# A change to a kernel

A Trainium2 kernel in raw Bass. Each change is traced through the code before it is run; then its result is given, and at the end why.

## The inputs

From the reference program:

~~~python
kernel_name = 'mk_dlrm_tower_d1_rec_r8_ce9ed8'
~~~

The reference program's inputs, by name, type and shape:

~~~text
dense_ctx: float32 [1024, 16]
ids: int32 [1024, 39]
tbl_0: float32 [1250, 16]
tbl_1: float32 [12500, 16]
tbl_2: float32 [12500, 16]
tbl_3: float32 [125000, 16]
tbl_4: float32 [1000, 16]
tbl_5: float32 [1000, 16]
tbl_6: float32 [12500, 16]
tbl_7: float32 [12500, 16]
tbl_8: float32 [125000, 16]
tbl_9: float32 [1000, 16]
tbl_10: float32 [1250, 16]
tbl_11: float32 [1000, 16]
tbl_12: float32 [1000, 16]
tbl_13: float32 [1250, 16]
tbl_14: float32 [125000, 16]
tbl_15: float32 [1250, 16]
tbl_16: float32 [125000, 16]
tbl_17: float32 [1000, 16]
tbl_18: float32 [1000, 16]
tbl_19: float32 [125000, 16]
tbl_20: float32 [12500, 16]
tbl_21: float32 [125000, 16]
tbl_22: float32 [12500, 16]
tbl_23: float32 [12500, 16]
tbl_24: float32 [1250, 16]
tbl_25: float32 [1250, 16]
tbl_26: float32 [12500, 16]
tbl_27: float32 [125000, 16]
tbl_28: float32 [1000, 16]
tbl_29: float32 [125000, 16]
tbl_30: float32 [1250, 16]
tbl_31: float32 [1250, 16]
tbl_32: float32 [125000, 16]
tbl_33: float32 [1250, 16]
tbl_34: float32 [1250, 16]
tbl_35: float32 [12500, 16]
tbl_36: float32 [125000, 16]
tbl_37: float32 [12500, 16]
tbl_38: float32 [12500, 16]
W_top1: float32 [400, 512]
b_top1: float32 [512]
W_top2: float32 [512, 256]
b_top2: float32 [256]
W_top3: float32 [256, 1]
L0_rec_W0: float32 [128, 1521]
L0_rec_b0: float32 [128]
L0_rec_W1: float32 [128, 4992]
L0_rec_b1: float32 [128]
L0_rec_W2: float32 [128, 4992]
L0_rec_b2: float32 [128]
~~~

## The kernel

This version passes the check below.

~~~python
from contextlib import ExitStack
import concourse.bass as bass
from concourse import mybir
P = 128
B, F, D, H = 1024, 39, 16, 128
TILES = B // P
GB = P // D
GPT = P // GB
SHIFTS = (F + 1) // 2
WRAP = F + SHIFTS - 1
SPK = P // F
KR = SPK * F
KT = -(-SHIFTS // SPK)
KLAST = (SHIFTS - (KT - 1) * SPK) * F
QG = 4
QUARTERS = GPT // QG
QC = QG * P
LAYOUTS = SHIFTS + SPK
NDENSE, N1, N2 = 16, 512, 256
FJ = F + 1
JC = 4
CHUNKS = -(-F // JC)
DVE_CHUNKS = [1, 3, 5, 7]
ACT_CHUNKS = [0, 2, 4, 6, 8, 9]
DC, AC = len(DVE_CHUNKS), len(ACT_CHUNKS)
ACT_BANKS = 3
SLOTS = 4
STEPS = DC * JC
POOL_STEPS = AC - 1
PARTS = 2 + JC
PAIR = 2
PPT = GPT // PAIR
ZLEAD, XLEAD = 4, 3
L0_PLACES = [(0, 3), (0, 4), (0, 6), (0, 8), (0, 9), (1, 0), (1, 1)]
X_ONE_PLACES = [(7, 1), (7, 8), (8, 5), (9, 1)]
X_F_PLACES = [(7, 1), (8, 0), (8, 4), (9, 1)]
EARLY = 21
GATHER_PLACES = [1, 3, 5]
XT = 6
F32 = mybir.dt.float32
F32R = mybir.dt.float32r
I32 = mybir.dt.int32
ALU = mybir.AluOpType
ACT = mybir.ActivationFunctionType
AX_X = mybir.AxisListType.X
def wait(eng, sem, t, per_tile, n):
    if isinstance(t, int) and t * per_tile + n <= 0:
        return
    eng.wait_ge(sem, t * per_tile + n)
def chunk_j(c):
    return range(JC * c, min(JC * c + JC, F))
def dlrm_cin_kernel(nc, tables, ids, dense_t, w0a, w0b, b0, w1_t, b1, w2_t, b2,
                    wt1, bt1, wt2, bt2, wt3, identity, row_mask, out):
    ctx = ExitStack()
    with ctx:
        def sb(name, shape, dt=F32):
            return ctx.enter_context(nc.sbuf_tensor(name, shape, dt))
        def pb(name):
            return ctx.enter_context(nc.psum_tensor(name, [P, 512], F32))
        def sem(name):
            return ctx.enter_context(nc.semaphore(name))
        w1_hi = sb("w1_hi", [P, F * H], F32R)
        w1_lo = sb("w1_lo", [P, F * H], F32R)
        w2 = sb("w2", [P, F, H])
        w0_hi = sb("w0_hi", [KR, KT, H], F32R)
        w0_lo = sb("w0_lo", [KR, KT, H], F32R)
        wt1_z = sb("wt1_z", [P, 3, N1])
        wt1_dense = sb("wt1_dense", [NDENSE, N1])
        wt2_sb = sb("wt2_sb", [P, N1 // P, N2])
        wt3_sb = sb("wt3_sb", [P, N2 // P])
        bt1_sb = sb("bt1_sb", [P, N1 // P])
        bt2_sb = sb("bt2_sb", [P, N2 // P])
        b0_sb = sb("b0_sb", [P, 1])
        b0_16 = sb("b0_16", [P, 1])
        b1_rows = sb("b1_rows", [P, H])
        b2_sb = sb("b2_sb", [P, 1])
        b2_16 = sb("b2_16", [P, 1])
        ident = sb("ident", [P, P])
        mask = sb("mask", [P, GB])
        dense = sb("dense", [NDENSE, B])
        ids_tile = sb("ids_tile", [P, F], I32)
        emb = sb("emb", [P, WRAP * D])
        x_f = sb("x_f", [P, P, D])
        x_bd = sb("x_bd", [P, GPT, F])
        x_now = sb("x_now", [P, 4, FJ])
        x_same = sb("x_same", [P, 2, QC])
        x_shift = sb("x_shift", [P, 2, KT, QC])
        z = sb("z", [P, KT, P])
        z_hi = sb("z_hi", [P, 2, KT, PAIR * P], F32R)
        z_lo = sb("z_lo", [P, 2, KT, PAIR * P], F32R)
        x1_hi = sb("x1_hi", [P, 4 * P], F32R)
        x1_lo = sb("x1_lo", [P, 4 * P], F32R)
        scaled = sb("scaled", [P, SLOTS, JC * H])
        w0_two = scaled[0:KR, :, :].rearrange("p s n -> p (s n)")[:, 0:2 * KT * H].rearrange(
            "p (a k h) -> p a k h", a=2, k=KT)
        parts = sb("parts", [P, 2, PARTS, H])
        x2 = sb("x2", [P, 2, H])
        x_diag = sb("x_diag", [P, 2, GB, FJ])
        g_sb = sb("g_sb", [P, FJ, P])
        w1_raw = g_sb[:, 0:F, :].rearrange("k j h -> k (j h)")
        res0 = sb("res0", [P, P])
        z_top = sb("z_top", [P, 3, P])
        h1 = sb("h1", [P, N1 // P, P])
        h2 = sb("h2", [P, N2 // P, P])
        y_sb = x_f[64:65, 0:P // D, :].rearrange("p b d -> p (b d)")
        y_act = [pb(f"y_act{n}") for n in range(ACT_BANKS)]
        y_dve = [pb("y_dve0"), pb("y_dve1")]
        cin0 = pb("cin0")[:, 0:PAIR * P]
        g_ps = pb("g_ps")
        misc = pb("misc")
        s_ids = sem("ids_loaded")
        s_gather = sem("gathered")
        s_w1 = sem("w1_loaded")
        s_w0 = sem("w0_loaded")
        s_w2 = sem("w2_loaded")
        s_const = sem("consts_loaded")
        s_top = sem("top_loaded")
        s_ones = sem("ones_set")
        s_w1hi = sem("w1_hi_made")
        s_w1lo = sem("w1_lo_made")
        s_w0sum = sem("w0_summed")
        s_w0hi = sem("w0_hi_made")
        s_w0lo = sem("w0_lo_made")
        s_zhi = sem("z_hi_made")
        s_zlo = sem("z_lo_made")
        s_bias = sem("biases_made")
        s_xt = sem("x_transposed")
        s_xf = sem("x_f_written")
        s_xbd = sem("x_bd_written")
        s_z = sem("z_made")
        s_now = sem("x_now_made")
        s_wrap = sem("emb_wrapped")
        s_lay = [sem("x_laid_out_even"), sem("x_laid_out_odd")]
        s_cin0 = sem("cin0_summed")
        s_x1hi = sem("x1_hi_made")
        s_x1lo = sem("x1_lo_made")
        s_res0 = sem("res0_made")
        s_yact = sem("y_for_act")
        s_ydve = sem("y_for_dve")
        s_scaled = sem("scaled")
        s_steps = sem("dve_steps")
        s_pool = sem("pool_steps")
        s_x2 = sem("x2_made")
        s_diag = sem("x_diag_made")
        s_g = sem("g_summed")
        s_gc = sem("g_written")
        s_cin2 = sem("cin2_summed")
        s_ztop0 = sem("z_top0_made")
        s_ztop1 = sem("z_top1_made")
        s_ztop2 = sem("z_top2_made")
        s_h1p = sem("h1_summed")
        s_h1 = sem("h1_made")
        s_h2p = sem("h2_summed")
        s_h2 = sem("h2_made")
        s_yp = sem("y_summed")
        s_y = sem("y_made")
        s_out = sem("y_stored")
        block = ctx.enter_context(nc.Block())
        def tiles(eng, body):
            body(0, True, False)
            with eng.Fori(1, TILES - 1) as t:
                body(t, False, False)
            body(TILES - 1, False, True)
        @block.sync
        def _(sp):
            def load_ids(t, row=None):
                wait(sp, s_gather, t, 16 * F, 0)
                sp.dma_start(ids_tile[:, :], ids[bass.ds(t * P if row is None else row, P), :]).then_inc(s_ids, 16)
            load_ids(0)
            sp.dma_start(ident[:, :], identity).then_inc(s_const, 16)
            sp.dma_start(mask[:, :], row_mask).then_inc(s_const, 16)
            sp.dma_start(b0_sb[:, :], b0).then_inc(s_const, 16)
            sp.dma_start(b2_sb[:, :], b2).then_inc(s_const, 16)
            sp.dma_start(b1_rows[:, :], bass.AP(b1.tensor, 0, [[0, P], [1, H]])).then_inc(s_const, 16)
            sp.dma_start(w0_two[:, 0], w0a).then_inc(s_w0, 16)
            sp.dma_start(w0_two[:, 1], w0b).then_inc(s_w0, 16)
            sp.dma_start(w1_raw, w1_t).then_inc(s_w1, 16)
            sp.dma_start(w2[:, :, :], w2_t).then_inc(s_w2, 16)
            sp.dma_start(wt1_z[:, :, :], wt1[0:3 * H, :].rearrange("(l p) n -> p l n", p=P)).then_inc(s_top, 16)
            sp.dma_start(wt1_dense[:, :], wt1[3 * H:3 * H + NDENSE, :]).then_inc(s_top, 16)
            sp.dma_start(wt2_sb[:, :, :], wt2.rearrange("(l p) n -> p l n", p=P)).then_inc(s_top, 16)
            sp.dma_start(wt3_sb[:, :], wt3).then_inc(s_top, 16)
            sp.dma_start(bt1_sb[:, :], bt1).then_inc(s_top, 16)
            sp.dma_start(bt2_sb[:, :], bt2).then_inc(s_top, 16)
            sp.dma_start(dense[:, :], dense_t).then_inc(s_top, 16)
            def lay_out(t, q):
                wait(sp, s_z, t, GPT, QG * (q - 1))
                if q == 0:
                    wait(sp, s_xf, t, 4, 4)
                cols = x_f[:, :, :].rearrange("f b d -> f (b d)")[:, q * QC:(q + 1) * QC]
                for k in range(SPK):
                    sp.dma_start(x_same[k * F:(k + 1) * F, q % 2, :], cols[0:F, :]).then_inc(s_lay[q % 2], 16)
                for s in range(SHIFTS):
                    row = s % SPK * F
                    sp.dma_start(x_shift[row:row + F, q % 2, s // SPK, :], cols[s:s + F, :]).then_inc(s_lay[q % 2], 16)
            def store(t, row=None):
                wait(sp, s_y, t, 1, 1)
                sp.dma_start(out[:, bass.ds(t * P if row is None else row, P)], y_sb).then_inc(s_out, 16)
            def body(t, first, last):
                ids_row = out_row = None
                if not first and not last:
                    ids_row, out_row = sp.snap((t + 2) * P), sp.snap((t - 1) * P)
                lay_out(t, 2)
                if not first:
                    store(t - 1, out_row)
                lay_out(t, 3)
                if not last:
                    load_ids(t + 2, ids_row)
                    lay_out(t + 1, 0)
                    lay_out(t + 1, 1)
            load_ids(1)
            sp.wait_ge(s_ones, 2)
            lay_out(0, 0)
            lay_out(0, 1)
            tiles(sp, body)
            store(TILES - 1)
            sp.wait_ge(s_out, 16 * TILES)
        @block.gpsimd
        def _(pool):
            def gather(t, fields):
                for f in fields:
                    nc.gpsimd.indirect_dma_start(
                        out=emb[:, f * D:(f + 1) * D], out_offset=None, in_=tables[f],
                        in_offset=bass.IndirectOffsetOnAxis(ap=ids_tile[:, f:f + 1], axis=0),
                    ).then_inc(s_gather, 16)
            def gather_waits(t):
                wait(pool, s_ids, t, 16, 16)
                wait(pool, s_xt, t, XT, -2)
            def add(t, n, out_, a, b):
                wait(pool, s_pool, t, GPT * POOL_STEPS, n)
                nc.gpsimd.tensor_tensor(out_, a, b, ALU.add).then_inc(s_pool, 1)
            def body(t, first, last):
                for i in range(GPT):
                    total = parts[:, i % 2, 2:PARTS, :].rearrange("p s h -> p (s h)")
                    if i == GPT - EARLY // 3 and not last:
                        gather_waits(t + 2)
                    wait(pool, s_x2, t, GPT, i - 1)
                    for m in range(1, AC):
                        wait(pool, s_scaled, t, GPT * AC, AC * i + m + 1)
                        n = len(chunk_j(ACT_CHUNKS[m])) * H
                        slot = (AC * i + m) % SLOTS
                        add(t, POOL_STEPS * i + m - 1, total[:, 0:n],
                            scaled[:, (slot - 1) % SLOTS, :] if m == 1 else total[:, 0:n], scaled[:, slot, 0:n])
                        if m in GATHER_PLACES and not last:
                            n = GATHER_PLACES.index(m)
                            if i < (F - EARLY) // 3:
                                gather(t + 1, [EARLY + 3 * i + n])
                            if i >= GPT - EARLY // 3:
                                gather(t + 2, [3 * (i - GPT + EARLY // 3) + n])
            gather_waits(0)
            gather(0, range(F))
            gather_waits(1)
            gather(1, range(EARLY))
            tiles(pool, body)
        @block.scalar
        def _(act):
            def x_f_copy(t, a):
                wait(act, s_xt, t, XT, a + 1)
                if a == 0:
                    for odd in range(2):
                        wait(act, s_lay[odd], t, 16 * LAYOUTS * QUARTERS // 2, 0)
                nc.scalar.copy(x_f[0:WRAP, :, 4 * a:4 * a + 4].rearrange("f b d -> f d b"),
                               misc[0:WRAP, 0:4 * P].rearrange("f (d b) -> f d b", d=4)).then_inc(s_xf, 1)
            def z_high(t, i):
                wait(act, s_cin0, t, PPT, i // PAIR - 1)
                wait(act, s_z, t, GPT, i + 1)
                c = i % PAIR * P
                nc.scalar.copy(z_hi[0:KR, i // PAIR % 2, :, c:c + P], z[0:KR, :, :]).then_inc(s_zhi, 1)
            def x1_high(t, pair):
                wait(act, s_yact, t, GPT * AC, PAIR * AC * (pair - 1))
                wait(act, s_cin0, t, PPT, pair + 1)
                c = pair % 2 * PAIR * P
                nc.scalar.activation(x1_hi[:, c:c + PAIR * P], cin0, ACT.Identity, bias=b0_sb[:, 0:1]).then_inc(s_x1hi, 1)
            def g_copy(t, i):
                wait(act, s_g, t, GPT, i + 1)
                if i == 0:
                    wait(act, s_cin2, t, 1, 0)
                    wait(act, s_ztop1, t, 1, 0)
                nc.scalar.copy(g_sb[:, :, GB * i:GB * i + GB].rearrange("k j b -> k b j"),
                               g_ps[:, 0:GB * FJ].rearrange("k (b j) -> k b j", b=GB)).then_inc(s_gc, 1)
            def scale(t, i, m):
                c = ACT_CHUNKS[m]
                slot = (AC * i + m) % SLOTS
                wait(act, s_yact, t, GPT * AC, AC * i + m + 1)
                q = AC * i + m - SLOTS
                n = POOL_STEPS * (q // AC) + max(q % AC - 1, 0) + 1
                wait(act, s_pool, t, GPT * POOL_STEPS, n)
                for k, j in enumerate(chunk_j(c)):
                    ins = nc.scalar.activation(scaled[:, slot, k * H:(k + 1) * H],
                                               y_act[(AC * i + m) % ACT_BANKS][:, k * H:(k + 1) * H], ACT.Copy,
                                               scale=x_now[:, i % 4, j:j + 1])
                ins.then_inc(s_scaled, 1)
            def res1_copy(t):
                wait(act, s_gc, t, GPT, GPT)
                wait(act, s_h1p, t, 1, 0)
                nc.scalar.copy(z_top[:, 1, :], g_sb[:, F, :]).then_inc(s_ztop1, 1)
            def res2_copy(t):
                wait(act, s_cin2, t, 1, 1)
                nc.scalar.activation(z_top[:, 2, :], misc[:, 0:P], ACT.Identity, bias=b2_16[:, 0:1]).then_inc(s_ztop2, 1)
            def relu1(t):
                wait(act, s_h1p, t, 1, 1)
                wait(act, s_h2p, t, 1, 0)
                for m in range(N1 // P):
                    ins = nc.scalar.activation(h1[:, m, :], misc[:, m * P:(m + 1) * P], ACT.Relu, bias=bt1_sb[:, m:m + 1])
                ins.then_inc(s_h1, 1)
            def relu2(t):
                wait(act, s_h2p, t, 1, 1)
                wait(act, s_yp, t, 1, 0)
                for m in range(N2 // P):
                    ins = nc.scalar.activation(h2[:, m, :], misc[:, m * P:(m + 1) * P], ACT.Relu, bias=bt2_sb[:, m:m + 1])
                ins.then_inc(s_h2, 1)
            def y_copy(t):
                wait(act, s_yp, t, 1, 1)
                wait(act, s_out, t, 16, 0)
                nc.scalar.copy(y_sb, misc[0:1, 0:P]).then_inc(s_y, 1)
            def body(t, first, last):
                for i in range(GPT):
                    wait(act, s_now, t, GPT, i + 1)
                    for m in range(AC):
                        scale(t, i, m)
                        if m == 0:
                            if i > 1:
                                g_copy(t, i - 2)
                            elif not first:
                                g_copy(t - 1, GPT - 2 + i)
                        if m == 1:
                            if i % PAIR == PAIR - 1 and not (last and i + 1 >= GPT):
                                x1_high(t, (i + 1) // PAIR)
                            if not (last and i + ZLEAD >= GPT):
                                z_high(t, i + ZLEAD)
                        if not last and (i, m) in X_F_PLACES:
                            x_f_copy(t + 1, X_F_PLACES.index((i, m)))
                    if not first:
                        if i == 1:
                            res1_copy(t - 1)
                            res2_copy(t - 1)
                        if i == 2:
                            relu1(t - 1)
                        if i == 3:
                            relu2(t - 1)
                        if i == 4:
                            y_copy(t - 1)
            act.wait_ge(s_w0sum, 1)
            nc.scalar.copy(w0_hi[:, :, :], w0_two[:, 0]).then_inc(s_w0hi, 1)
            act.wait_ge(s_w1, 16)
            nc.scalar.copy(w1_hi[:, :], w1_raw).then_inc(s_w1hi, 1)
            for a in range(4):
                x_f_copy(0, a)
            act.wait_ge(s_const, 80)
            for i in range(ZLEAD):
                z_high(0, i)
            x1_high(0, 0)
            act.wait_ge(s_top, 16 * 7)
            act.wait_ge(s_bias, 2)
            act.wait_ge(s_w1lo, 1)
            act.wait_ge(s_w0lo, 1)
            tiles(act, body)
            g_copy(TILES - 1, GPT - 2)
            g_copy(TILES - 1, GPT - 1)
            res1_copy(TILES - 1)
            res2_copy(TILES - 1)
            relu1(TILES - 1)
            relu2(TILES - 1)
            y_copy(TILES - 1)
        @block.vector
        def _(dve):
            def x_bd_copy(t, half):
                wait(dve, s_xt, t, XT, 5 + half)
                g0 = half * GPT // 2
                wait(dve, s_now, t, GPT, g0 - GPT // 2)
                src = misc[:, 0:GPT // 2 * F].rearrange("p (g f) -> p g f", f=F)
                nc.vector.tensor_copy(x_bd[:, g0:g0 + GPT // 2, :], src).then_inc(s_xbd, 1)
            def wrap(t):
                wait(dve, s_gather, t, 16 * F, 16 * F)
                wait(dve, s_xt, t, XT, -2)
                nc.vector.tensor_copy(emb[:, F * D:WRAP * D], emb[:, 0:(WRAP - F) * D]).then_inc(s_wrap, 1)
            def products(t, i):
                q = i // QG
                wait(dve, s_lay[q % 2], t, 16 * LAYOUTS * QUARTERS // 2, 16 * LAYOUTS * (q // 2 + 1))
                wait(dve, s_zhi, t, GPT, i)
                wait(dve, s_zlo, t, GPT, i)
                cols = slice(i % QG * P, (i % QG + 1) * P)
                nc.vector.tensor_tensor(z[0:KR, :, :], x_same[0:KR, q % 2, cols].unsqueeze(1).broadcast_to([KR, KT, P]),
                                        x_shift[0:KR, q % 2, :, cols], ALU.mult).then_inc(s_z, 1)
            def z_low(t, i):
                wait(dve, s_cin0, t, PPT, i // PAIR - 1)
                wait(dve, s_zhi, t, GPT, i + 1)
                pair, c = i // PAIR % 2, i % PAIR * P
                nc.vector.tensor_tensor(z_lo[0:KR, pair, :, c:c + P], z[0:KR, :, :],
                                        z_hi[0:KR, pair, :, c:c + P].bitcast(F32), ALU.subtract).then_inc(s_zlo, 1)
            def x_now_copy(t, i):
                g = i % GPT
                wait(dve, s_xbd, t, 2, 2 * (i // GPT) + (1 if g < GPT // 2 else 2))
                wait(dve, s_scaled, t, GPT * AC, AC * (i - 3))
                wait(dve, s_steps, t, GPT * STEPS, STEPS * (i - 3))
                wait(dve, s_diag, t, GPT, i - 3)
                nc.vector.tensor_copy(x_now[:, i % 4, 0:F], x_bd[:, g, 0:F]).then_inc(s_now, 1)
            def res0_sum(t, pair):
                if pair % PPT == 0:
                    wait(dve, s_ztop0, t, 1, pair // PPT)
                wait(dve, s_x1hi, t, PPT, pair + 1)
                b = pair % PPT * PAIR * GB
                nc.vector.tensor_reduce(res0[:, b:b + PAIR * GB], cin0.rearrange("h (b d) -> h b d", d=D),
                                        AX_X, ALU.add).then_inc(s_res0, 1)
            def x1_low(t, pair):
                wait(dve, s_x1hi, t, PPT, pair + 1)
                wait(dve, s_yact, t, GPT * AC, PAIR * AC * (pair - 1))
                c = pair % 2 * PAIR * P
                nc.vector.scalar_tensor_tensor(out=x1_lo[:, c:c + PAIR * P], in0=cin0, scalar=b0_sb[:, 0:1],
                                               in1=x1_hi[:, c:c + PAIR * P].bitcast(F32), op0=ALU.add,
                                               op1=ALU.subtract).then_inc(s_x1lo, 1)
            def multiply_add(t, i, m):
                wait(dve, s_ydve, t, GPT * DC, DC * i + m + 1)
                bank = y_dve[(DC * i + m) % 2]
                for k, j in enumerate(chunk_j(DVE_CHUNKS[m])):
                    n = JC * m + k
                    acc = parts[:, i % 2, n % 2, :]
                    y = bank[:, k * H:(k + 1) * H]
                    x = x_now[:, i % 4, j:j + 1]
                    wait(dve, s_steps, t, GPT * STEPS, STEPS * i + n - 1)
                    if n == 0:
                        wait(dve, s_x2, t, GPT, i - 1)
                    if n == 1:
                        ins = nc.vector.tensor_scalar(acc, y, x, None, ALU.mult)
                    else:
                        ins = nc.vector.scalar_tensor_tensor(out=acc, in0=y, scalar=x,
                                                             in1=b1_rows[:, :] if n == 0 else acc,
                                                             op0=ALU.mult, op1=ALU.add)
                    ins.then_inc(s_steps, 1)
            def x2_sum(t, i):
                wait(dve, s_pool, t, GPT * POOL_STEPS, POOL_STEPS * (i + 1))
                wait(dve, s_steps, t, GPT * STEPS, STEPS * (i + 1))
                wait(dve, s_g, t, GPT, i - 1)
                nc.vector.tensor_reduce(x2[:, i % 2, :], parts[:, i % 2, :, :].rearrange("p s h -> p h s"), AX_X,
                                        ALU.add).then_inc(s_x2, 1)
            def x_diagonal(t, i):
                wait(dve, s_g, t, GPT, i - 1)
                nc.vector.tensor_tensor(x_diag[:, i % 2, :, :], mask[:, :].unsqueeze(2).broadcast_to([P, GB, FJ]),
                                        x_now[:, i % 4, :].unsqueeze(1).broadcast_to([P, GB, FJ]),
                                        ALU.mult).then_inc(s_diag, 1)
            def body(t, first, last):
                for i in range(GPT):
                    wait(dve, s_now, t, GPT, i + 1)
                    multiply_add(t, i, 0)
                    if not (last and i + ZLEAD >= GPT):
                        products(t, i + ZLEAD)
                    multiply_add(t, i, 1)
                    if i % PAIR == PAIR - 1 and not (last and i + 1 >= GPT):
                        x1_low(t, (i + 1) // PAIR)
                    multiply_add(t, i, 2)
                    if i > 0:
                        x2_sum(t, i - 1)
                    elif not first:
                        x2_sum(t - 1, GPT - 1)
                    if i == GPT - 1:
                        wait(dve, s_res0, t, PPT, PPT)
                        wait(dve, s_h1p, t, 1, 0)
                        nc.vector.tensor_scalar(z_top[:, 0, :], res0[:, :], b0_16[:, 0:1], None,
                                                ALU.add).then_inc(s_ztop0, 1)
                    if i % PAIR == PAIR - 1 and not (last and i + 1 >= GPT):
                        res0_sum(t, (i + 1) // PAIR)
                    multiply_add(t, i, 3)
                    x_diagonal(t, i)
                    if not (last and i + ZLEAD >= GPT):
                        z_low(t, i + ZLEAD)
                    if not (last and i + XLEAD >= GPT):
                        x_now_copy(t, i + XLEAD)
                    if not last and i in (11, 13):
                        x_bd_copy(t + 1, int(i == 13))
                    if not last and i == 6:
                        wrap(t + 1)
            nc.vector.memset(x_now[:, :, F:FJ], 1.0).then_inc(s_ones, 1)
            nc.vector.memset(x_shift[:, :, KT - 1, :], 0.0).then_inc(s_ones, 1)
            dve.wait_ge(s_const, 80)
            nc.vector.tensor_scalar(b0_16[:, :], b0_sb[:, :], float(D), None, ALU.mult).then_inc(s_bias, 1)
            nc.vector.tensor_scalar(b2_16[:, :], b2_sb[:, :], float(D), None, ALU.mult).then_inc(s_bias, 1)
            dve.wait_ge(s_w0, 32)
            nc.vector.tensor_tensor(w0_two[:, 0], w0_two[:, 0], w0_two[:, 1], ALU.add).then_inc(s_w0sum, 1)
            dve.wait_ge(s_w0hi, 1)
            nc.vector.tensor_tensor(w0_lo[:, :, :], w0_two[:, 0], w0_hi[:, :, :].bitcast(F32),
                                    ALU.subtract).then_inc(s_w0lo, 1)
            dve.wait_ge(s_w1hi, 1)
            nc.vector.tensor_tensor(w1_lo[:, :], w1_raw, w1_hi[:, :].bitcast(F32),
                                    ALU.subtract).then_inc(s_w1lo, 1)
            wrap(0)
            x_bd_copy(0, 0)
            x_bd_copy(0, 1)
            for i in range(ZLEAD):
                products(0, i)
                z_low(0, i)
            for i in range(XLEAD):
                x_now_copy(0, i)
            res0_sum(0, 0)
            x1_low(0, 0)
            dve.wait_ge(s_bias, 2)
            dve.wait_ge(s_ones, 2)
            tiles(dve, body)
            x2_sum(TILES - 1, GPT - 1)
        @block.tensor
        def _(pe):
            def x_one_waits(t, a):
                if a == 0:
                    wait(pe, s_gather, t, 16 * F, 16 * F)
                    wait(pe, s_wrap, t, 1, 1)
                    wait(pe, s_y, t, 1, -1)
                    wait(pe, s_xbd, t, 2, 0)
                else:
                    wait(pe, s_xf, t, 4, a)
            def x_two_waits(t, half):
                wait(pe, s_xf, t, 4, 4)
                if half == 1:
                    wait(pe, s_xbd, t, 2, 1)
            def x_stage_one(t, a):
                for k in range(4):
                    d = 4 * a + k
                    ins = nc.tensor.transpose(misc[0:WRAP, k * P:(k + 1) * P],
                                              emb[:, :].rearrange("p (f d) -> p f d", d=D)[:, :, d], ident[:, :])
                ins.then_inc(s_xt, 1)
            def x_stage_two(t, half):
                for k in range(GPT // 2):
                    g = half * GPT // 2 + k
                    ins = nc.tensor.transpose(misc[:, k * F:(k + 1) * F], x_f[0:F, GB * g:GB * g + GB, :],
                                              ident[0:F, 0:F])
                ins.then_inc(s_xt, 1)
            def layer0(t, pair, k):
                if k == 0:
                    wait(pe, s_zlo, t, GPT, PAIR * pair + PAIR)
                    wait(pe, s_x1lo, t, PPT, pair)
                    wait(pe, s_res0, t, PPT, pair)
                rows = KR if k < KT - 1 else KLAST
                for n, (w, x) in enumerate(((w0_hi, z_hi), (w0_lo, z_hi), (w0_hi, z_lo))):
                    ins = nc.tensor.matmul(cin0, w[0:rows, k, :], x[0:rows, pair % 2, k, :],
                                           start=(k == 0 and n == 0), stop=(k == KT - 1 and n == 2))
                if k == KT - 1:
                    ins.then_inc(s_cin0, 1)
            def layer1_chunk(t, i, c):
                if c == 0:
                    wait(pe, s_x1lo, t, PPT, i // PAIR + 1)
                if c in ACT_CHUNKS:
                    n = AC * i + ACT_CHUNKS.index(c)
                    bank, ready = y_act[n % ACT_BANKS], s_yact
                    wait(pe, s_scaled, t, GPT * AC, n + 1 - ACT_BANKS)
                else:
                    n = DC * i + DVE_CHUNKS.index(c)
                    bank, ready = y_dve[n % 2], s_ydve
                    wait(pe, s_steps, t, GPT * STEPS, JC * (n - 1))
                lo, hi = JC * c * H, min(JC * c + JC, F) * H
                for p, (x, w) in enumerate(((x1_hi, w1_hi), (x1_hi, w1_lo), (x1_lo, w1_hi))):
                    ins = nc.tensor.matmul(bank[:, 0:hi - lo], x[:, i % 4 * P:(i % 4 + 1) * P], w[:, lo:hi], start=(p == 0), stop=(p == 2))
                ins.then_inc(ready, 1)
            def g_matmul(t, i):
                wait(pe, s_x2, t, GPT, i + 1)
                wait(pe, s_gc, t, GPT, i)
                nc.tensor.matmul(g_ps[:, 0:GB * FJ], x2[:, i % 2, :], x_diag[:, i % 2, :, :],
                                 start=True, stop=True).then_inc(s_g, 1)
            def layer2(t, js, last=False):
                for j in js:
                    if j == 0:
                        wait(pe, s_gc, t, GPT, GPT)
                        wait(pe, s_y, t, 1, 0)
                        wait(pe, s_xbd, t, 2, 2 if last else 4)
                    ins = nc.tensor.matmul(misc[:, 0:P], w2[:, j, :], g_sb[:, j, :], start=(j == 0), stop=(j == F - 1))
                    if j == F - 1:
                        ins.then_inc(s_cin2, 1)
            def top1(t, m):
                if m == 0:
                    wait(pe, s_ztop0, t, 1, 1)
                    wait(pe, s_ztop1, t, 1, 1)
                    wait(pe, s_ztop2, t, 1, 1)
                for k in range(3):
                    nc.tensor.matmul(misc[:, m * P:(m + 1) * P], wt1_z[:, k, m * P:(m + 1) * P], z_top[:, k, :],
                                     start=(k == 0), stop=False)
                ins = nc.tensor.matmul(misc[:, m * P:(m + 1) * P], wt1_dense[:, m * P:(m + 1) * P],
                                       dense[:, bass.ds(t * P, P)], start=False, stop=True)
                if m == N1 // P - 1:
                    ins.then_inc(s_h1p, 1)
            def top2(t, m):
                wait(pe, s_h1, t, 1, 1)
                for k in range(N1 // P):
                    ins = nc.tensor.matmul(misc[:, m * P:(m + 1) * P], wt2_sb[:, k, m * P:(m + 1) * P], h1[:, k, :],
                                           start=(k == 0), stop=(k == N1 // P - 1))
                if m == N2 // P - 1:
                    ins.then_inc(s_h2p, 1)
            def top3(t):
                wait(pe, s_h2, t, 1, 1)
                for k in range(N2 // P):
                    ins = nc.tensor.matmul(misc[0:1, 0:P], wt3_sb[:, k:k + 1], h2[:, k, :],
                                           start=(k == 0), stop=(k == N2 // P - 1))
                ins.then_inc(s_yp, 1)
            def body(t, first, last):
                for i in range(GPT):
                    for c in range(CHUNKS):
                        if not last and (i, c) in X_ONE_PLACES:
                            x_one_waits(t + 1, X_ONE_PLACES.index((i, c)))
                        if not last and i in (11, 13) and c == 6:
                            x_two_waits(t + 1, int(i == 13))
                        layer1_chunk(t, i, c)
                        if (i % PAIR, c) in L0_PLACES and not (last and i + PAIR >= GPT):
                            layer0(t, i // PAIR + 1, L0_PLACES.index((i % PAIR, c)))
                        if c == CHUNKS - 1:
                            if i > 0:
                                g_matmul(t, i - 1)
                            elif not first:
                                g_matmul(t - 1, GPT - 1)
                        if not first:
                            if i == 1 and c >= 2:
                                layer2(t - 1, range(5 * (c - 2), min(5 * (c - 2) + 5, F)))
                            if i == 2 and c in (4, 5, 6, 8):
                                top1(t - 1, (4, 5, 6, 8).index(c))
                            if i == 3 and c in (5, 6):
                                top2(t - 1, c - 5)
                            if i == 4 and c == 5:
                                top3(t - 1)
                        if not last:
                            if (i, c) in X_ONE_PLACES:
                                x_stage_one(t + 1, X_ONE_PLACES.index((i, c)))
                            if i in (11, 13) and c == 6:
                                x_stage_two(t + 1, int(i == 13))
            pe.wait_ge(s_const, 80)
            for a in range(4):
                x_one_waits(0, a)
                x_stage_one(0, a)
            for half in range(2):
                x_two_waits(0, half)
                x_stage_two(0, half)
            pe.wait_ge(s_w0lo, 1)
            for k in range(KT):
                layer0(0, 0, k)
            pe.wait_ge(s_w1lo, 1)
            pe.wait_ge(s_w2, 16)
            pe.wait_ge(s_top, 16 * 7)
            tiles(pe, body)
            g_matmul(TILES - 1, GPT - 1)
            layer2(TILES - 1, range(F), last=True)
            for m in range(N1 // P):
                top1(TILES - 1, m)
            for m in range(N2 // P):
                top2(TILES - 1, m)
            top3(TILES - 1)
def kernel(**inputs):
    import numpy as np
    import concourse.bacc as bacc
    from concourse.bass_utils import run_bass_kernel_spmd
    nc = bacc.Bacc("TRN2", target_bir_lowering=False, num_devices=1)
    a = {k: np.asarray(v) for k, v in inputs.items()}
    w0 = np.concatenate([a["L0_rec_W0"], np.zeros((H, 1), np.float32)], axis=1)
    zero = F * F
    i1 = np.tile(np.arange(F), SHIFTS)
    i2 = (i1 + np.repeat(np.arange(SHIFTS), F)) % F
    order_a, order_b = np.full(KT * KR, zero), np.full(KT * KR, zero)
    order_a[:len(i1)] = i1 * F + i2
    order_b[:len(i1)] = np.where(i1 == i2, zero, i2 * F + i1)
    def pair_rows(order):
        return np.ascontiguousarray(w0[:, order].T.reshape(KT, KR, H).transpose(1, 0, 2))
    def by_k(w):
        return w.reshape(H, F, H).transpose(2, 1, 0)
    arrays = {f"tbl_{f}": a[f"tbl_{f}"] for f in range(F)}
    arrays |= {
        "ids": np.concatenate([a["ids"], a["ids"][:P]]),
        "dense_t": a["dense_ctx"].T,
        "w0a": pair_rows(order_a), "w0b": pair_rows(order_b), "b0": a["L0_rec_b0"].reshape(H, 1),
        "w1_t": by_k(a["L0_rec_W1"]).reshape(H, F * H), "b1": a["L0_rec_b1"],
        "w2_t": by_k(a["L0_rec_W2"]), "b2": a["L0_rec_b2"].reshape(H, 1),
        "wt1": a["W_top1"], "bt1": a["b_top1"].reshape(N1 // P, P).T,
        "wt2": a["W_top2"], "bt2": a["b_top2"].reshape(N2 // P, P).T,
        "wt3": a["W_top3"].reshape(N2 // P, P).T,
        "identity": np.eye(P, dtype=np.float32),
        "row_mask": np.repeat(np.eye(GB, dtype=np.float32), D, axis=0),
    }
    arrays = {f"in_{k}": np.ascontiguousarray(v) for k, v in arrays.items()}
    args = [nc.dram_tensor(k, v.shape, mybir.dt.from_np(v.dtype), kind="ExternalInput").ap() for k, v in arrays.items()]
    out = nc.dram_tensor("out_y", (1, B), F32, kind="ExternalOutput").ap()
    dlrm_cin_kernel(nc, args[:F], *args[F:], out)
    r = run_bass_kernel_spmd(nc, [arrays], core_ids=[0])
    return r.results[0]["out_y"].reshape(B, 1)
~~~

## The check

Each version is built for the chip and then run in the instruction-level simulator with its race detector on. The run must end, and the outputs must be finite and agree with the reference within bounds. A version can fail by a data race, a semaphore race, a deadlock, NaN or inf, wrong values, a read of memory that it has not written, or a refusal by the build. The simulator fills memory that was never written with NaN and refuses most reads of bytes that still belong to an earlier tile.

## Change 1, to the kernel above

~~~diff
--- before.py
+++ after.py
@@ -50,7 +50,7 @@
 def chunk_j(c):
     return range(JC * c, min(JC * c + JC, F))
 def dlrm_cin_kernel(nc, tables, ids, dense_t, w0a, w0b, b0, w1_t, b1, w2_t, b2,
-                    wt1, bt1, wt2, bt2, wt3, identity, row_mask, out):
+                    wt1, bt1, wt2, bt2, wt3, identity, spreads, row_mask, out):
     ctx = ExitStack()
     with ctx:
         def sb(name, shape, dt=F32):
@@ -94,6 +94,8 @@
         w0_two = scaled[0:KR, :, :].rearrange("p s n -> p (s n)")[:, 0:2 * KT * H].rearrange(
             "p (a k h) -> p a k h", a=2, k=KT)
         parts = sb("parts", [P, 2, PARTS, H])
+        spread = parts[0:WRAP, :, :, :].rearrange("f a p h -> f (a p h)")[:, 0:(KT + 1) * KR].rearrange(
+            "f (n r) -> f n r", n=KT + 1)
         x2 = sb("x2", [P, 2, H])
         x_diag = sb("x_diag", [P, 2, GB, FJ])
         g_sb = sb("g_sb", [P, FJ, P])
@@ -105,9 +107,13 @@
         y_sb = x_f[64:65, 0:P // D, :].rearrange("p b d -> p (b d)")
         y_act = [pb(f"y_act{n}") for n in range(ACT_BANKS)]
         y_dve = [pb("y_dve0"), pb("y_dve1")]
-        cin0 = pb("cin0")[:, 0:PAIR * P]
+        cin0_bank = pb("cin0")
+        cin0 = cin0_bank[:, 0:PAIR * P]
         g_ps = pb("g_ps")
         misc = pb("misc")
+        one_banks = [misc, g_ps, y_act[0], y_act[1]]
+        two_banks = [y_act[2], y_dve[0]]
+        first_banks = [y_act[2], y_dve[0], y_dve[1], cin0_bank, *one_banks]
         s_ids = sem("ids_loaded")
         s_gather = sem("gathered")
         s_w1 = sem("w1_loaded")
@@ -130,6 +136,9 @@
         s_z = sem("z_made")
         s_now = sem("x_now_made")
         s_wrap = sem("emb_wrapped")
+        s_spread = sem("first_quarter_spread")
+        s_first_act = sem("first_quarter_written_by_act")
+        s_first_dve = sem("first_quarter_written_by_dve")
         s_lay = [sem("x_laid_out_even"), sem("x_laid_out_odd")]
         s_cin0 = sem("cin0_summed")
         s_x1hi = sem("x1_hi_made")
@@ -156,6 +165,16 @@
         s_y = sem("y_made")
         s_out = sem("y_stored")
         block = ctx.enter_context(nc.Block())
+        def first_copy(copy, m, written):
+            pair = m % (len(first_banks) // 2)
+            cols = slice(m // (len(first_banks) // 2) * PAIR * P, (m // (len(first_banks) // 2) + 1) * PAIR * P)
+            bank = first_banks[m][0:KR, :].rearrange("r (k n) -> r k n", k=2)
+            if pair == 0:
+                copy(x_same[0:KR, 0, cols], bank[:, 0, :])
+                ins = copy(x_shift[0:KR, 0, 0, cols], bank[:, 1, :])
+            else:
+                ins = copy(x_shift[0:KR, 0, 2 * pair - 1:2 * pair + 1, cols], bank)
+            ins.then_inc(written, 1)
         def tiles(eng, body):
             body(0, True, False)
             with eng.Fori(1, TILES - 1) as t:
@@ -172,6 +191,7 @@
             sp.dma_start(b0_sb[:, :], b0).then_inc(s_const, 16)
             sp.dma_start(b2_sb[:, :], b2).then_inc(s_const, 16)
             sp.dma_start(b1_rows[:, :], bass.AP(b1.tensor, 0, [[0, P], [1, H]])).then_inc(s_const, 16)
+            sp.dma_start(spread, spreads).then_inc(s_const, 16)
             sp.dma_start(w0_two[:, 0], w0a).then_inc(s_w0, 16)
             sp.dma_start(w0_two[:, 1], w0b).then_inc(s_w0, 16)
             sp.dma_start(w1_raw, w1_t).then_inc(s_w1, 16)
@@ -210,7 +230,6 @@
                     lay_out(t + 1, 1)
             load_ids(1)
             sp.wait_ge(s_ones, 2)
-            lay_out(0, 0)
             lay_out(0, 1)
             tiles(sp, body)
             store(TILES - 1)
@@ -254,13 +273,13 @@
             tiles(pool, body)
         @block.scalar
         def _(act):
-            def x_f_copy(t, a):
+            def x_f_copy(t, a, bank=misc):
                 wait(act, s_xt, t, XT, a + 1)
                 if a == 0:
                     for odd in range(2):
-                        wait(act, s_lay[odd], t, 16 * LAYOUTS * QUARTERS // 2, 0)
+                        wait(act, s_lay[odd], t, 16 * LAYOUTS * QUARTERS // 2, 16 * LAYOUTS * (odd - 1))
                 nc.scalar.copy(x_f[0:WRAP, :, 4 * a:4 * a + 4].rearrange("f b d -> f d b"),
-                               misc[0:WRAP, 0:4 * P].rearrange("f (d b) -> f d b", d=4)).then_inc(s_xf, 1)
+                               bank[0:WRAP, 0:4 * P].rearrange("f (d b) -> f d b", d=4)).then_inc(s_xf, 1)
             def z_high(t, i):
                 wait(act, s_cin0, t, PPT, i // PAIR - 1)
                 wait(act, s_z, t, GPT, i + 1)
@@ -345,11 +364,16 @@
             act.wait_ge(s_w1, 16)
             nc.scalar.copy(w1_hi[:, :], w1_raw).then_inc(s_w1hi, 1)
             for a in range(4):
-                x_f_copy(0, a)
-            act.wait_ge(s_const, 80)
-            for i in range(ZLEAD):
+                x_f_copy(0, a, one_banks[a])
+            act.wait_ge(s_const, 16 * 6)
+            for i in range(0, ZLEAD, PAIR):
+                for m in range(2 * i, 2 * i + 2 * PAIR, 2):
+                    act.wait_ge(s_spread, m + 1)
+                    first_copy(nc.scalar.copy, m, s_first_act)
                 z_high(0, i)
-            x1_high(0, 0)
+                if i == PAIR:
+                    x1_high(0, 0)
+                z_high(0, i + 1)
             act.wait_ge(s_top, 16 * 7)
             act.wait_ge(s_bias, 2)
             act.wait_ge(s_w1lo, 1)
@@ -364,11 +388,11 @@
             y_copy(TILES - 1)
         @block.vector
         def _(dve):
-            def x_bd_copy(t, half):
+            def x_bd_copy(t, half, bank=misc):
                 wait(dve, s_xt, t, XT, 5 + half)
                 g0 = half * GPT // 2
                 wait(dve, s_now, t, GPT, g0 - GPT // 2)
-                src = misc[:, 0:GPT // 2 * F].rearrange("p (g f) -> p g f", f=F)
+                src = bank[:, 0:GPT // 2 * F].rearrange("p (g f) -> p g f", f=F)
                 nc.vector.tensor_copy(x_bd[:, g0:g0 + GPT // 2, :], src).then_inc(s_xbd, 1)
             def wrap(t):
                 wait(dve, s_gather, t, 16 * F, 16 * F)
@@ -376,7 +400,7 @@
                 nc.vector.tensor_copy(emb[:, F * D:WRAP * D], emb[:, 0:(WRAP - F) * D]).then_inc(s_wrap, 1)
             def products(t, i):
                 q = i // QG
-                wait(dve, s_lay[q % 2], t, 16 * LAYOUTS * QUARTERS // 2, 16 * LAYOUTS * (q // 2 + 1))
+                wait(dve, s_lay[q % 2], t, 16 * LAYOUTS * QUARTERS // 2, 16 * LAYOUTS * (q // 2 + q % 2))
                 wait(dve, s_zhi, t, GPT, i)
                 wait(dve, s_zlo, t, GPT, i)
                 cols = slice(i % QG * P, (i % QG + 1) * P)
@@ -471,7 +495,7 @@
                         wrap(t + 1)
             nc.vector.memset(x_now[:, :, F:FJ], 1.0).then_inc(s_ones, 1)
             nc.vector.memset(x_shift[:, :, KT - 1, :], 0.0).then_inc(s_ones, 1)
-            dve.wait_ge(s_const, 80)
+            dve.wait_ge(s_const, 16 * 6)
             nc.vector.tensor_scalar(b0_16[:, :], b0_sb[:, :], float(D), None, ALU.mult).then_inc(s_bias, 1)
             nc.vector.tensor_scalar(b2_16[:, :], b2_sb[:, :], float(D), None, ALU.mult).then_inc(s_bias, 1)
             dve.wait_ge(s_w0, 32)
@@ -483,15 +507,24 @@
             nc.vector.tensor_tensor(w1_lo[:, :], w1_raw, w1_hi[:, :].bitcast(F32),
                                     ALU.subtract).then_inc(s_w1lo, 1)
             wrap(0)
-            x_bd_copy(0, 0)
-            x_bd_copy(0, 1)
-            for i in range(ZLEAD):
+            for i in range(0, ZLEAD, PAIR):
+                for m in range(2 * i + 1, 2 * i + 2 * PAIR, 2):
+                    dve.wait_ge(s_spread, m + 1)
+                    first_copy(nc.vector.tensor_copy, m, s_first_dve)
+                dve.wait_ge(s_first_act, i + PAIR)
+                dve.wait_ge(s_first_dve, i + PAIR)
                 products(0, i)
                 z_low(0, i)
-            for i in range(XLEAD):
-                x_now_copy(0, i)
-            res0_sum(0, 0)
-            x1_low(0, 0)
+                if i == PAIR:
+                    x1_low(0, 0)
+                    res0_sum(0, 0)
+                products(0, i + 1)
+                z_low(0, i + 1)
+                if i == 0:
+                    for half in range(2):
+                        x_bd_copy(0, half, two_banks[half])
+                    for n in range(XLEAD):
+                        x_now_copy(0, n)
             dve.wait_ge(s_bias, 2)
             dve.wait_ge(s_ones, 2)
             tiles(dve, body)
@@ -510,18 +543,25 @@
                 wait(pe, s_xf, t, 4, 4)
                 if half == 1:
                     wait(pe, s_xbd, t, 2, 1)
-            def x_stage_one(t, a):
+            def x_stage_one(t, a, bank=misc):
                 for k in range(4):
                     d = 4 * a + k
-                    ins = nc.tensor.transpose(misc[0:WRAP, k * P:(k + 1) * P],
+                    ins = nc.tensor.transpose(bank[0:WRAP, k * P:(k + 1) * P],
                                               emb[:, :].rearrange("p (f d) -> p f d", d=D)[:, :, d], ident[:, :])
                 ins.then_inc(s_xt, 1)
-            def x_stage_two(t, half):
+            def x_stage_two(t, half, bank=misc):
                 for k in range(GPT // 2):
                     g = half * GPT // 2 + k
-                    ins = nc.tensor.transpose(misc[:, k * F:(k + 1) * F], x_f[0:F, GB * g:GB * g + GB, :],
+                    ins = nc.tensor.transpose(bank[:, k * F:(k + 1) * F], x_f[0:F, GB * g:GB * g + GB, :],
                                               ident[0:F, 0:F])
                 ins.then_inc(s_xt, 1)
+            def first_fill(m):
+                pair, half = m % (len(first_banks) // 2), m // (len(first_banks) // 2)
+                b = slice(half * PAIR * GB, (half + 1) * PAIR * GB)
+                for k in range(2):
+                    ins = nc.tensor.matmul(first_banks[m][0:KR, k * PAIR * P:(k + 1) * PAIR * P],
+                                           spread[:, 2 * pair + k, :], x_f[0:WRAP, b, :], start=True, stop=True)
+                ins.then_inc(s_spread, 1)
             def layer0(t, pair, k):
                 if k == 0:
                     wait(pe, s_zlo, t, GPT, PAIR * pair + PAIR)
@@ -616,16 +656,24 @@
                                 x_stage_one(t + 1, X_ONE_PLACES.index((i, c)))
                             if i in (11, 13) and c == 6:
                                 x_stage_two(t + 1, int(i == 13))
-            pe.wait_ge(s_const, 80)
+            pe.wait_ge(s_const, 16 * 6)
+            x_one_waits(0, 0)
             for a in range(4):
-                x_one_waits(0, a)
-                x_stage_one(0, a)
+                x_stage_one(0, a, one_banks[a])
+            pe.wait_ge(s_xf, 4)
+            for m in range(len(first_banks)):
+                first_fill(m)
+            pe.wait_ge(s_first_act, 1)
+            pe.wait_ge(s_first_dve, 1)
             for half in range(2):
-                x_two_waits(0, half)
-                x_stage_two(0, half)
+                x_stage_two(0, half, two_banks[half])
             pe.wait_ge(s_w0lo, 1)
+            pe.wait_ge(s_first_dve, 2)
             for k in range(KT):
                 layer0(0, 0, k)
+            pe.wait_ge(s_first_act, len(first_banks) // 2)
+            pe.wait_ge(s_first_dve, len(first_banks) // 2)
+            pe.wait_ge(s_xbd, 2)
             pe.wait_ge(s_w1lo, 1)
             pe.wait_ge(s_w2, 16)
             pe.wait_ge(s_top, 16 * 7)
@@ -650,6 +698,11 @@
     order_a, order_b = np.full(KT * KR, zero), np.full(KT * KR, zero)
     order_a[:len(i1)] = i1 * F + i2
     order_b[:len(i1)] = np.where(i1 == i2, zero, i2 * F + i1)
+    spreads = np.zeros((WRAP, KT + 1, KR), np.float32)
+    spreads[i1[:KR], 0, np.arange(KR)] = 1
+    for shift in range(SHIFTS):
+        for i in range(F):
+            spreads[i + shift, 1 + shift // SPK, shift % SPK * F + i] = 1
     def pair_rows(order):
         return np.ascontiguousarray(w0[:, order].T.reshape(KT, KR, H).transpose(1, 0, 2))
     def by_k(w):
@@ -665,6 +718,7 @@
         "wt2": a["W_top2"], "bt2": a["b_top2"].reshape(N2 // P, P).T,
         "wt3": a["W_top3"].reshape(N2 // P, P).T,
         "identity": np.eye(P, dtype=np.float32),
+        "spreads": spreads,
         "row_mask": np.repeat(np.eye(GB, dtype=np.float32), D, axis=0),
     }
     arrays = {f"in_{k}": np.ascontiguousarray(v) for k, v in arrays.items()}
~~~

### Trace

1. The diff, in order.
- New argument `spreads`.
- `spread` is a view of `parts` (58 partitions, 8*117 = 936 of 1536 floats).
- `cin0_bank`, `one_banks`, `two_banks` and `first_banks` name existing PSUM banks.
- Three semaphores are added: `s_spread`, `s_first_act`, `s_first_dve`.
- `first_copy` moves a bank into `x_same`/`x_shift` slot 0.
- SP gains a sixth load on `s_const` and loses `lay_out(0, 0)`.
- ACT: `x_f_copy` gets a bank argument and a new `s_lay` threshold; its prologue is reordered.
- DVE: `x_bd_copy` gets a bank argument, `products` a new threshold; its prologue is reordered.
- PE: bank arguments, `first_fill`, a new prologue.
- The host builds `spreads`.

2. Constants: F=39, SHIFTS=20, WRAP=58, SPK=3, KR=117, KT=7, LAYOUTS=23, GPT=16, QUARTERS=4. One `lay_out` adds 16*23 = 368 to its semaphore. `s_const` now reaches 96, and ACT, DVE and PE all wait for `16 * 6`, the full count.

3. Does anyone overwrite `spread` too early? `parts` is next written by `multiply_add`, which waits on `s_ydve`, and by the GpSimd `add`, which waits on `s_scaled`, itself behind `s_yact`. PE raises both only in `layer1_chunk`, after all of `first_fill`. Closed.

4. Layout thresholds with one even layout missing. After tile 0, `s_lay[0]` is 368 and `s_lay[1]` is 736. `x_f_copy(1, 0)` waits for 736 - 368 = 368 and for 736. In `products`, tile 0 needs 0, 368, 368, 736 for q = 0..3; tile 1, q=0, needs 736, which is tile 0's q=2 plus tile 1's q=0. For a middle tile t, q=0 needs 736t and the sum is 368 + 736(t-1) + 368 = 736t. The counts agree.

5. The removed `lay_out(0, 0)` also carried a wait. In `lay_out`:
`wait(sp, s_z, t, GPT, QG * (q - 1))`
`if q == 0: wait(sp, s_xf, t, 4, 4)`
The `s_xf` wait exists only for q = 0. In the earlier prologue, `lay_out(0, 0)` ran first on SP, so its `s_xf >= 4` stood in front of `lay_out(0, 1)` too. Now `lay_out(0, 1)` is first. What does it wait for?

6. SP's waits before it: `load_ids(1)` waits `s_gather >= 624`; `sp.wait_ge(s_ones, 2)` waits for two memsets. In `lay_out(0, 1)` the `s_z` term is 0*16 + 4*0 = 0, and `wait` returns without a wait at `t * per_tile + n <= 0`. The `s_xf` line is skipped because q is 1. So 23 DMAs are issued that read `cols`, which is `x_f[..., 512:1024]`, that is b = 32..63.

7. Who writes those bytes? ACT's `x_f_copy(0, a)`, for a = 0..3, writes `x_f[0:WRAP, :, 4a:4a+4]` over all 128 b. It starts after `s_xt >= a + 1`, which PE raises after waiting for `s_gather` 624 and `s_wrap` 1. SP passes on the same gather count, so the two run side by side: SP's reads have no edge from ACT's writes. Does any edge go the other way, making the reads finish first? `x_f_copy(0, 0)` has `s_lay` thresholds 16*23*(-1) and 0, both dropped. Neither order exists: SBUF reads by DMA and writes by ScalarE on the same `x_f` bytes are unordered.

8. Can queue position rescue it? The DMA page of the Trainium skill says a completion semaphore is the ordering available between a DMA and what it depends on; here SP waits on none of ACT's. The transposes, four ACT copies of 512 elements and the wrap all follow the gather, whereas SP issues its DMAs after the same event. Some reads would very likely even meet unwritten `x_f`, so NaN could travel to `x_shift[..., 1, ...]` and surface in `products(0, 4)`. The conflict with ACT's writes comes before that use.

9. The remaining places. `first_fill(m)` writes [117, 256] twice into bank m from 58-partition operands, and `x_f` is read only after `pe.wait_ge(s_xf, 4)`. That wait covers ACT's four reads of `one_banks`. In `first_copy`, pair 0 gives `x_same` and k=0; pairs 1..3 give k = 1:3, 3:5, 5:7, matching `spread[:, 2 * pair + k, :]`. Legal operands.

10. `x_stage_two` into `y_act[2]` and `y_dve[0]` (m = 0 and 1) waits for one copy from each engine, which are exactly those. `layer0(0, 0, 0)` uses `cin0_bank` (m = 3), DVE's second copy, behind `s_first_dve >= 2`. The body waits for all copies, four on each engine, and `s_xbd >= 2` before reusing the banks. Closed.

11. Is there a cycle? DVE: m 1, 3, products 0, z_low 0, products 1, z_low 1, `x_bd_copy`, m 5, 7, products 2, z_low 2, `x1_low`. ACT: m 0, 2, z_high 0, 1, then m 4, 6, z_high 2, `x1_high`, z_high 3. PE needs only `s_zlo` 2 for `layer0`, which then feeds `x1_high` and `x1_low`. `products(0, 2)` needs both first-copy counts at 4, met by then. No cycle. `lay_out(0, 2)` writes slot 0 only after `s_z >= 4`. Closed.

12. Ranking. The lost `s_xf` wait ahead of `lay_out(0, 1)` leaves DMA reads of `x_f` unordered with ACT's writes on every schedule. NaN through `products(0, 4)` is a later consequence of it. Deadlock, semaphore counts and PSUM reuse come out clean. The forecast is a data race on `x_f`.

Verdict before the run: it fails with a data race (chance of passing: 3 in 100).

### Result

The version read memory that it had not written, or went out of bounds.

~~~text
RuntimeError: Attempt to read data for sbuf tensor x_f (id: 27) accessed memory that's uninitialized
~~~

## Trying a fix

Steps 5 to 7 found this fault: the message's uninitialized `x_f` tensor is the source `cols` of `lay_out(0, 1)`, whose DMAs lost the `s_xf >= 4` wait with `lay_out(0, 0)`. SP must wait for all four ACT copies before issuing it.

~~~diff
--- before.py
+++ after.py
@@ -231,4 +231,5 @@
             load_ids(1)
             sp.wait_ge(s_ones, 2)
+            sp.wait_ge(s_xf, 4)
             lay_out(0, 1)
             tiles(sp, body)
~~~

`s_xf` reaches 4 after ACT's four copies, so every layout read of tile 0 follows the writes. Those copies need the gather, `wrap(0)`, `s_w1` and PE's transposes, none of which waits for this layout, so no cycle appears. Tile 1 raises `s_xf` again only after `s_lay[1]` reaches 736. The remaining risk is a fault that the early stop hid, such as in the prologue's PSUM handovers or the rewrite of the zeroed `x_shift` rows; their waits look complete. Chance of passing: 90 in 100.

The patched version passed the check.

The run confirms that waiting for ACT's four copies before `lay_out(0, 1)` is enough for the check; the patched version was not run on a chip. The patch cures the fault. It gives up only the unsafe overlap of the layout DMAs with those copies, and `lay_out(0, 0)` stays removed. Later tiles need no mending, since `lay_out(t + 1, 0)` still carries the wait ahead of `lay_out(t + 1, 1)` on SP.

## Why change 1 failed

A reader on another engine needs a wait that puts it behind its producer's write, directly or through a chain of other waits. The rule comes from the code and from the Trainium skill's overview, which says that engines synchronize only through semaphores. Before the change, the q = 0 call ahead on SP's queue protected these DMAs. A chip would be harmed too: nothing holds the DMAs behind ACT's writes, so stale bytes could enter `x_shift`.

The trace in hindsight. Steps 5 to 7 found the missing wait, but step 12 named the wrong first report. Step 8 said some reads "would very likely even meet unwritten `x_f`", then sent those bytes on as NaN to `products(0, 4)`, as if the read itself would be let through and the race reported first. The check's own text lists a read of memory the version has not written as a failure in itself.

The order was printed: SP is released by `s_gather` at 624, while ACT's first write of `x_f` needs that same gather, then `wrap(0)`, then PE's transposes. This is tile 0, so no older data lay in `x_f`, and the first reads very likely come before the first writes. Step 7's claim that no edge orders the two stands, so the race is real as well, only not what was reported. Its phrase that the two "run side by side" passed over ACT's longer chain.

To carry over. When a change deletes a call, list the waits inside it that also stood in front of later work on the same queue. If the buffer has no earlier contents, trace whether the reader is released before the first writer, since the simulator can then report an unwritten read.
